# A change to a kernel

A Trainium2 kernel in raw Bass. Each change is traced through the code before it is run; then its result is given, and at the end why.

## The inputs

The reference program's inputs, by name, type and shape:

~~~text
L0_attn_x: float32 [8, 256, 256]
L0_attn_w_qkv: float32 [768, 256]
L0_attn_w_lr: float32 [6, 256]
L0_attn_w_o: float32 [256, 256]
L0_attn_w0: float32 [2, 128, 128]
L0_attn_w1: float32 [2, 128, 128]
L0_attn_w2: float32 [2, 128, 128]
L0_attn_o_norm_w: float32 [128]
L0_ffn_gate_w: float32 [16, 256]
L0_ffn_w13: float32 [16, 352, 256]
L0_ffn_w2: float32 [16, 256, 176]
L0_ffn_sw13: float32 [704, 256]
L0_ffn_sw2: float32 [256, 352]
L0_c: float32 [8, 256]
L0_wmod: float32 [256, 1536]
~~~

## The kernel

This version passes the check below. Parts that the changes do not touch are left out, as marked.

~~~python
import math
import struct
from contextlib import ExitStack
import concourse.bass as bass
from concourse import mybir
F32 = mybir.dt.float32
F32R = mybir.dt.float32r
BF16 = mybir.dt.bfloat16
ALU = mybir.AluOpType
ACT = mybir.ActivationFunctionType
AX = mybir.AxisListType
P = 128
B, L, D = 8, 256, 256
T = B * L
NT = T // P
TPB = L // P
BLK = 512
NBLK = T // BLK
KC = D // P
NH, HD = 2, 128
QKV = 3 * D
NLR = 3 * NH
NMAT = B * NH * 3
MPG = BLK // P
NGRP = NMAT // MPG
E, I, TOPK = 16, 176, 6
IS = 2 * I
ROWS = E * I + IS
CH = -(-ROWS // P)
CPG = 5
NWG = CH // CPG
SPLITS = 3
CROWS = E + 1
WCOLS = KC * 2 * P + D
LN_EPS = 1e-5
L2_EPS = 1e-5
BASE_LR = 0.01
BASE_LR_INV = BASE_LR + math.log(-math.expm1(-BASE_LR))
NS_COEFFS = [(4.0848, -6.8946, 2.927), (3.9505, -6.3029, 2.6377), (3.7418, -5.5913, 2.3037),
# ... lines 40 to 45 stand in the diff
    return struct.unpack("<f", struct.pack("<I", bits))[0]
NS = [tuple(as_bf16(v) for v in abc) for abc in NS_COEFFS]
def build(nc, x_d, c_d, wmod_d, qkvw_d, w02_d, w1_d, wnat_d, wo_d, onw_d, gate_d, sel_d, ident_d, moew_d, out_d):
    ctx = ExitStack()
    with ctx:
# ... lines 51 to 53 left out
        def region(nbytes):
            at = top[0]
# ... lines 56 to 58 left out
        def at(name, shape, dt, offset):
            return nc.alloc_sbuf_tensor_at(name, shape, dt, offset=offset)
        def sb(name, shape, dt):
            n = 1
            for s in shape[1:]:
                n *= s
            return at(name, shape, dt, region(n * (2 if dt == BF16 else 4)))
        K16 = T * 2 * 4
        R_x = region(K16)
        R_q = region(K16)
        R_k = region(K16)
        R_v = region(K16)
        R_qT = region(K16)
# ... lines 72 to 77 stand in the diff
        x = at("x", [P, NT, D], F32, R_x)
        qk = at("qk", [P, 2 * NH, NT, P], F32, R_q)
        v = at("v", [P, NH, NT, P], F32, R_v)
        qT = at("qT", [P, NH, T], F32, R_qT)
        kT = at("kT", [P, NH, T], F32, R_kT)
        vT = at("vT", [P, NH, T], F32, R_vT)
        h1T = at("h1T", [P, KC, T], F32, R_dw)
# ... lines 85 to 94 stand in the diff
        wlo = [at("wlo0", [P, CPG, WCOLS], F32R, R_v), at("wlo1", [P, CPG, WCOLS], F32R, R_x)]
        def carve(start, names):
            made, where = [], start
            for name, shape, dt in names:
                n = 2 if dt == BF16 else 4
                for s in shape[1:]:
                    n *= s
                made.append(at(name, shape, dt, where))
                where += (n + 31) // 32 * 32
            return made, where
        (wmod, xn, sq, ohot, garow, gaab, gasg), end = carve(R_tmp, [
            ("wmod", [P, KC, 6 * D], F32), ("xn", [P, 4, D], F32), ("sq", [P, 2, BLK], F32), ("ohot", [B, B, P], F32),
            ("garow", [B, D], F32), ("gaab", [B, D], F32), ("gasg", [B, D], F32)])
        assert end <= R_wo
        (qkvw,), end = carve(R_qT, [("qkvw", [P, KC, QKV + NLR], F32)])
        assert end <= R_kT
        (woT, wnat), end = carve(end, [("woT", [P, NH, D], F32), ("wnat", [P, 6, P], F32)])
        assert end <= R_kT
        names = [(f"{n}{i}", [P, 4, P], F32) for i in range(2) for n in ("s_", "hid", "dhb", "dgb", "kl0", "kl2", "vl1")]
        tb, end = carve(R_tmp, names + [("sg", [P, 4, P], F32), ("u", [P, 4, P], F32)])
# ... lines 115 to 133 stand in the diff
        identb = sb("identb", [P, P], BF16)
        aI = sb("aI", [P, NS_STEPS, P], BF16)
        ones = sb("ones", [P, P], F32)
        w02 = sb("w02", [P, NH, 2 * P], F32)
        w1s = sb("w1s", [P, NH, P], F32)
        gatew = sb("gatew", [P, KC, E], F32)
        sel = sb("sel", [SPLITS * CROWS, CH, P], BF16)
        c3T = sb("c3T", [SPLITS * CROWS, T], BF16)
        cT = sb("cT", [P, KC, B], F32)
        scT = sb("scT", [P, KC, B], F32)
        modc = sb("modc", [P, 6, KC, B], F32)
# ... lines 145 to 147 left out
        eps = sb("eps", [P, 1], F32)
        zero = sb("zero", [P, 1], F32)
        wss = sb("wss", [P, 6], F32)
# ... lines 151 to 156 stand in the diff
        lra = sb("lra", [P, NT, NLR], F32)
        lrs = sb("lrs", [P, NT, NLR], F32)
        lrq = sb("lrq", [P, NT, NLR], F32)
        lrp = sb("lrp", [P, NT, NLR], F32)
        lr = sb("lr", [P, NT, NLR], F32)
        fss = sb("fss", [P, NMAT], F32)
# ... lines 163 to 169 stand in the diff
        mx = sb("mx", [P, NT], F32)
        sm = sb("sm", [P, NT], F32)
        junk = sb("junk", [P, P], F32)
        banks = [ctx.enter_context(nc.psum_tensor(f"ps{i}", [P, 2 * BLK], F32)) for i in range(4)]
        def bank(i):
            return banks[i // 2][:, (i % 2) * BLK:(i % 2 + 1) * BLK]
        S = {n: sem(n) for n in (
            "ld_x0", "ld_x1", "ld_mod", "ld_qkv", "ld_c", "ld_wn", "ld_w", "ld_sel", "ld_raw0", "ld_raw1", "st_out",
            "const", "silu_c", "mod_ps", "mod_sb", "mod_ok", "ohot_ok", "ga_ps", "ga_sb", "ga_ok", "gb_ps", "gb_done", "wn_ss",
            "stat1", "stat", "sd", "rs_ok", "xn_ok", "tr_ps", "h1_ok",
            "qkv_ps", "qk_sb", "v_sb", "sq_ok", "ss_ok", "nrm", "nrm_ok", "sc_k", "sc_q", "at_ps", "at_sb_a", "at_sb_v",
            "lr_z", "lr_e", "lr_c", "lr_ok",
# ... lines 182 to 190 stand in the diff
        def bc(ap, n):
            return ap.to_broadcast(list(ap.shape[:-1]) + [n])
# ... lines 193 to 202 left out
        def c3_ps(blk):
            return bank(4 + blk % 2).bitcast(BF16)[0:SPLITS * CROWS, 0:BLK]
# ... lines 205 to 223 left out
        def _(po):
# ... lines 225 to 228 left out
            for t in range(NT):
                q_t = qk[:, 0:NH, t, :]
                po.tensor_tensor(q_t, q_t, bc(rn[:, 0:NH, t:t + 1], P), ALU.mult).then_inc(S["sc_q"], 1)
            po.wait_ge(S["lr_ok"], 1)
            po.wait_ge(S["sc_k"], NT)
            for b in range(B):
                i, t = b % 2, b * TPB
                if b >= 2:
                    po.wait_ge(S["dw_ps"], b - 1)
                for h in range(NH):
                    for dst, j in ((kl0, 0), (kl2, 2)):
                        out = dst[i][:, :, :].rearrange("p (t h) d -> p t h d", h=NH)[:, :, h, :]
                        po.tensor_tensor(out, qk[:, NH + h, t:t + TPB, :], bc(lr[:, t:t + TPB, 3 * h + j:3 * h + j + 1], P),
# ... lines 242 to 248 stand in the diff
                        po.wait_ge(S["x_init"], NGRP)
# ... lines 250 to 256 stand in the diff
                po.tensor_copy(whi[wg % 2][:, c, :], raw[:, j % 2, :]).then_inc(S["w_hi"], 1)
# ... lines 258 to 263 stand in the diff
            ac.dma_start(ident[:, :], ident_d).then_inc(S["ld_qkv"], 16)
            ac.dma_start(qkvw[:, :, :], qkvw_d).then_inc(S["ld_qkv"], 16)
            ac.wait_ge(S["const"], 3)
            ac.wait_ge(S["ld_c"], 16)
            ac.activation(scT[:, :, :], cT[:, :, :], ACT.Silu, bias=zero[:, :]).then_inc(S["silu_c"], 1)
            ac.wait_ge(S["ld_wn"], 48)
            for m in range(6):
                if m:
                    ac.wait_ge(S["wn_ss"], m)
                ac.activation(junk[:, :], wnat[:, m, :], ACT.Square, bias=zero[:, :], accum_out=wss[:, m:m + 1]).then_inc(S["wn_ss"], 1)
            ac.wait_ge(S["wn_ss"], 6)
            ac.activation(wss[:, :], wss[:, :], ACT.Sqrt, bias=zero[:, :]).then_inc(S["wn_ss"], 1)
# ... lines 276 to 278 left out
            for n in range(NBLK * KC):
                blk, c = divmod(n, KC)
                ac.wait_ge(S["tr_ps"], n + 1)
                for i in range(BLK // L):
                    b = blk * (BLK // L) + i
                    ac.activation(h1T[:, c, b * L:(b + 1) * L], bank(n % 4)[:, i * L:(i + 1) * L], ACT.Identity,
                                  scale=modc[:, CA, c, b:b + 1], bias=modc[:, SA, c, b:b + 1]).then_inc(S["h1_ok"], 1)
            for t in range(NT):
                ac.wait_ge(S["qkv_ps"], t + 1)
                ac.activation(qk[:, :, t, :], bank(4 + t % 2).rearrange("p (a d) -> p a d", d=P), ACT.Silu,
                              bias=zero[:, :]).then_inc(S["qk_sb"], 1)
                ac.activation(v[:, :, t, :], bank(6 + t % 2)[:, 0:NH * HD].rearrange("p (a d) -> p a d", d=P), ACT.Silu,
                              bias=zero[:, :]).then_inc(S["v_sb"], 1)
# ... lines 292 to 315 left out
            for b in range(B):
# ... lines 317 to 323 left out
                for tl in range(TPB):
                    for h in range(NH):
                        ac.activation(vl1[i][:, tl * NH + h, :], v[:, h, t + tl, :], ACT.Copy,
                                      scale=lr[:, t + tl, 3 * h + 1:3 * h + 2]).then_inc(S["b_vl"], 1)
# ... lines 328 to 336 left out
            for g in range(NGRP):
                ac.wait_ge(S["t_ps"], g + 1)
                ac.activation(XT[:, g * MPG:(g + 1) * MPG, :], xt_ps(g), ACT.Copy).then_inc(S["t_sb"], 1)
            for r in range(NGRP * NS_STEPS + 2):
                n = r
                if n < NGRP * NS_STEPS:
# ... lines 343 to 345 left out
                    ac.activation(Ar[:, n % 2, :], bank(n % 2), ACT.Copy, scale=NS[n // NGRP][1]).then_inc(S["a_sb"], 1)
                n = r - 2
                if n >= 0:
                    g = n % NGRP
# ... lines 350 to 397 stand in the diff
                ac.wait_ge(S["c3_ps"], blk + 1)
                ac.activation(c3T[:, blk * BLK:(blk + 1) * BLK], c3_ps(blk), ACT.Copy).then_inc(S["c3T_ok"], 1)
            NU = NWG * NBLK * CPG
            def high(n):
                ac.wait_ge(S["e_p"], n + 1)
                if n >= 3:
                    ac.wait_ge(S["e_dn"], n - 2)
                ac.activation(ahi[:, n % 3, :], pm[:, n % 3, :], ACT.Copy).then_inc(S["e_hi"], 1)
            for n in range(NU):
                ac.wait_ge(S["e_up"], n + 1)
# ... lines 408 to 414 left out
        def _(pe_):
            mm = pe_.matmul
# ... lines 417 to 485 left out
            for b in range(B):
# ... lines 487 to 492 left out
                for tl in range(TPB):
                    for h in range(NH):
                        tok = (b * TPB + tl) * P
# ... lines 496 to 502 left out
            pe_.wait_ge(S["f_ss"], NMAT)
            mm(bank(0)[:, 0:NMAT], ones[:, :], fss[:, :], start=True, stop=True).then_inc(S["f_ps"], 1)
            pe_.wait_ge(S["dw_sb"], NH * B)
            for g in range(NGRP):
                pe_.wait_ge(S["x_init"], g + 1)
                if g >= 2:
                    pe_.wait_ge(S["t_sb"], g - 1)
                for a in range(MPG):
# ... lines 511 to 517 stand in the diff
                    pe_.wait_ge(S["t_sb"], n + 1)
                    if n >= 2:
                        pe_.wait_ge(S["a_sb"], n - 1)
                    elif n == 0:
                        pe_.wait_ge(S["f_sd"], 1)
                    for a in range(MPG):
# ... lines 524 to 548 left out
                if 0 <= n < NR - NGRP:
                    g, m = n % NGRP, NGRP + n
                    pe_.wait_ge(S["x_sb"], n + 1)
                    pe_.wait_ge(S["t_sb"], m - 1)
# ... lines 553 to 652 stand in the diff
                pe_.wait_ge(S["e_lo"], n + 1)
                if c == 0 and n:
                    pe_.wait_ge(S["y_acc"], 2 * KC * (n // CPG))
                for f in range(KC):
                    cols = slice(KC * 2 * P + f * P, KC * 2 * P + (f + 1) * P)
                    hi, lo = whi[wg % 2][:, c, cols], wlo[wg % 2][:, c, cols]
# ... lines 659 to 689 stand in the diff
                ve.tensor_scalar(aI[:, k, :], ident[:, :], NS[k][0], None, ALU.mult).then_inc(S["const"], 1)
            ve.tensor_copy(ohot[:, :, :], bc(ident[0:B, 0:B].rearrange("p (b o) -> p b o", o=1), P)).then_inc(S["ohot_ok"], 1)
            for t in range(NT):
                if t % 8 == 0:
                    ve.wait_ge(S["ld_x0" if t == 0 else "ld_x1"], 16)
                ve.bn_stats(st[:, t, :], x[:, t, :]).then_inc(S["stat1"], 1)
            for t in range(NT):
                ve.wait_ge(S["stat1"], t + 1)
                ve.bn_aggr(mv[:, t, :], st[:, t, :]).then_inc(S["stat"], 1)
            ve.wait_ge(S["mod_ps"], 1)
            ve.tensor_copy(modc[:, :, :, :], bank(4)[:, 0:6 * KC * B].rearrange("p (j c b) -> p j c b", j=6, c=KC)).then_inc(S["mod_sb"], 1)
# ... lines 701 to 775 left out
            for b in range(B):
# ... lines 777 to 790 left out
                ve.tensor_tensor(dgb[i][:, :, :], dgb[i][:, :, :], dh_ps(i), ALU.mult).then_inc(S["b_dg"], 1)
# ... lines 792 to 795 left out
            ve.tensor_scalar(fnb[:, :], fnb[:, :], 1e-7, None, ALU.add).then_inc(S["f_b"], 1)
            ve.wait_ge(S["f_b"], 1)
            ve.reciprocal(finv[:, :], fnb[:, :]).then_inc(S["f_inv"], 1)
            ve.wait_ge(S["f_inv"], 1)
            for g in range(NGRP):
# ... lines 801 to 807 stand in the diff
                    if n >= 2:
                        ve.wait_ge(S["x_ps"], n - 1)
                    _, b_, c_ = NS[n // NGRP]
                    ve.scalar_tensor_tensor(out=Br[:, n % 2, :], in0=bank(2 + n % 2), scalar=c_ / (b_ * b_), in1=Ar[:, n % 2, :],
                                            op0=ALU.mult, op1=ALU.add).then_inc(S["b_sb"], 1)
                n = r - 3
                if 0 <= n < NR - NGRP:
# ... lines 815 to 879 stand in the diff
            def rstep(ins):
                nonlocal n_r
# ... lines 882 to 888 stand in the diff
            rstep(ve.tensor_reduce(sm[:, :], ex[:, :, :], AX.X, ALU.add))
            rstep(ve.reciprocal(sm[:, :], sm[:, :]))
            rstep(ve.tensor_tensor(pe[:, :, 0:E], ex[:, :, :], col(sm), ALU.mult))
            rstep(ve.memset(pe[:, :, E:E + 2], -1.0))
            for t in range(NT):
                ins = ve.max(top8[:, t, :], pe[:, t, 0:E])
# ... lines 895 to 911 left out
            ve.tensor_copy(c3[:, :, 2 * CROWS:2 * CROWS + E], r2[:, :, :]).then_inc(S["c3_ok"], 1)
            NU = NWG * NBLK * CPG
            def low(n):
# ... lines 915 to 917 left out
                ve.tensor_tensor(alo[:, n % 2, :], pm[:, n % 3, :], ahi[:, n % 3, :].bitcast(F32), ALU.subtract).then_inc(S["e_lo"], 1)
            def add_y(q):
                blk = q % NBLK
                ve.wait_ge(S["e_dn"], (q + 1) * CPG)
                for c in range(KC):
                    for i in range(BLK // L):
                        b = blk * (BLK // L) + i
# ... lines 925 to 931 stand in the diff
                if n < NU:
                    ve.wait_ge(S["e_sg"], n + 1)
                    if n >= 2:
                        ve.wait_ge(S["e_p"], n - 1)
                    ve.tensor_tensor(am[:, n % 2, :], sgm[:, n % 2, :], bank(2 + n % 2), ALU.mult).then_inc(S["e_a"], 1)
# ... lines 937 to 939 left out
                    ve.tensor_tensor(pm[:, n % 3, :], am[:, n % 2, :], bank(4 + n % 2), ALU.mult).then_inc(S["e_p"], 1)
                if 1 <= n <= NU:
                    low(n - 1)
def kernel(**inputs):
# ... lines 944 to 955 left out
    down = np.concatenate([a["L0_ffn_w2"].transpose(0, 2, 1).reshape(E * I, D), a["L0_ffn_sw2"].T, pad])
# ... lines 957 to 961 left out
    sel = np.zeros((SPLITS * CROWS, CH * P), np.float32)
# ... lines 963 to 986 left out
~~~

## The check

Each version is built for the chip and then run in the instruction-level simulator with its race detector on. The run must end, and the outputs must be finite and agree with the reference within bounds. A version can fail by a data race, a semaphore race, a deadlock, NaN or inf, wrong values, a read of memory that it has not written, or a refusal by the build. The simulator fills memory that was never written with NaN and refuses most reads of bytes that still belong to an earlier tile. The race detector takes semaphore waits and drains, with what follows from them, as order. Queue order serves between TensorE's matmuls and transposes, except in the row-tile case below; on another engine it does not order a compute instruction's write after an earlier compute instruction's read, whatever the distance. It also counts as data races, when nothing orders them, two engines on one PSUM bank and 32-partition quadrant, reads included; two matmuls from different row tiles of one tiling mode into one bank and quadrant; and two Pool instructions in which different Q7 cores both read or both write the same 16 partitions, the cores being counted from each operand's start partition. A wait on an engine's compute instruction covers its earlier compute instructions. Most reads of SBUF or PSUM bytes last written under another tensor's name are refused, padding included.

## Change 1, to the kernel above

~~~diff
--- before.py
+++ after.py
@@ -40,6 +40,7 @@
              (2.8769, -3.1427, 1.2046), (2.8366, -3.0525, 1.2012)]
 NS_STEPS = len(NS_COEFFS)
 SA, CA, GA, SB_, CB, GB = range(6)
+LG0 = BLK // 4
 def as_bf16(v):
     bits = struct.unpack("<I", struct.pack("<f", v))[0]
     bits = (bits + 0x7FFF + ((bits >> 16) & 1)) & 0xFFFF0000
@@ -72,6 +73,7 @@
         R_kT = region(K16)
         R_vT = region(K16)
         R_dw = region(NMAT * P * 4)
+        R_x1T = R_kT + NMAT * P * 4
         R_tmp = region(32768)
         R_wo = region(B * NH * D * 4)
         assert R_k == R_q + K16 and R_vT == R_kT + K16
@@ -85,10 +87,10 @@
         dw = at("dw", [P, NMAT, P], F32, R_dw)
         X = at("X", [P, NMAT, P], BF16, R_q)
         WT = at("WT", [P, NMAT, P], F32, R_kT)
-        oT = at("oT", [P, NH, T], F32, R_dw)
         h2T = at("h2T", [P, KC, T], F32, R_qT)
-        x1T = at("x1T", [P, KC, T], F32, R_kT)
-        h2hi = at("h2hi", [P, KC, T], F32R, R_vT)
+        x1T = at("x1T", [P, KC, T], F32, R_x1T)
+        h2hi = at("h2hi", [P, KC, T], F32R, R_x1T + K16)
+        assert R_x1T + 2 * K16 == R_dw + NMAT * P * 4
         h2lo = at("h2lo", [P, KC, T], F32R, R_q)
         wog = at("wog", [P, B, NH, D], F32, R_wo)
         whi = [at("whi0", [P, CPG, WCOLS], F32R, R_k), at("whi1", [P, CPG, WCOLS], F32R, R_wo)]
@@ -115,19 +117,20 @@
         assert end <= R_wo
         s_sb, hid, dhb, dgb, kl0, kl2, vl1 = ([tb[i], tb[7 + i]] for i in range(7))
         sg, u = tb[14], tb[15]
-        (XT, Ar, Br, wsq), end = carve(R_tmp, [
-            ("XT", [P, NMAT, P], BF16), ("Ar", [P, 2, BLK], BF16), ("Br", [P, 2, BLK], BF16), ("wsq", [P, 2, BLK], F32)])
+        (XT, Ar, Br), end = carve(R_tmp, [
+            ("XT", [P, NMAT, P], BF16), ("Ar", [P, 2, BLK], BF16), ("Br", [P, 2, BLK], BF16)])
         assert end <= R_wo
-        (g_sb, gh, osq), end = carve(R_tmp, [
-            ("g_sb", [P, 2, NH, L], F32), ("gh", [P, 2, NH, L], F32), ("osq", [P, 2, NH, L], F32)])
+        (g_sb, gh, osq, oT), end = carve(R_tmp, [
+            ("g_sb", [P, 2, NH, L], F32), ("gh", [P, 2, NH, L], F32), ("osq", [P, 2, NH, L], F32), ("oT", [P, 2, NH, L], F32)])
+        assert end <= R_tmp + 20480
         (ex, pe, top8, rep, msk, cmb, r1, r2, c3), end = carve(R_tmp, [
             ("ex", [P, NT, E], F32), ("pe", [P, NT, E + 2], F32), ("top8", [P, NT, 8], F32),
             ("rep", [P, NT, E + 2], F32), ("msk", [P, NT, E], F32), ("cmb", [P, NT, E], F32),
             ("r1", [P, NT, E], F32), ("r2", [P, NT, E], F32), ("c3", [P, NT, SPLITS * CROWS], BF16)])
-        (sgm, am, pm, ahi, alo), end = carve(R_dw, [
+        (sgm, am, pm, ahi, alo), end = carve(R_kT, [
             ("sgm", [P, 2, BLK], F32), ("am", [P, 2, BLK], F32), ("pm", [P, 3, BLK], F32)] + [
             ("ahi", [P, 3, BLK], F32R), ("alo", [P, 2, BLK], F32R)])
-        assert end <= R_tmp
+        assert end <= R_x1T
         (raw,), end = carve(R_tmp + 20480, [("raw", [P, 2, WCOLS], F32)])
         assert end <= R_wo
         ident = sb("ident", [P, P], F32)
@@ -151,6 +154,7 @@
         st = sb("st", [P, NT, 6], F32)
         mv = sb("mv", [P, NT, 2], F32)
         rstd = sb("rstd", [P, NT], F32)
+        var2 = sb("var2", [P, NT], F32)
         ss = sb("ss", [P, 2 * NH, NT], F32)
         rn = sb("rn", [P, 2 * NH, NT], F32)
         lrz = sb("lrz", [P, NT, NLR], F32)
@@ -163,7 +167,11 @@
         fnb = sb("fnb", [P, NMAT], BF16)
         finv = sb("finv", [P, NMAT], F32)
         rows = sb("rows", [P, NMAT], F32)
-        rows2 = sb("rows2", [P, NMAT], F32)
+        rowsn = sb("rowsn", [P, NMAT], F32)
+        rowsi = sb("rowsi", [P, NMAT], F32)
+        half = sb("half", [P, 6], F32)
+        mhalf = sb("mhalf", [P, 4], F32)
+        mone = sb("mone", [P, 6], F32)
         wsc = sb("wsc", [P, B, 6], F32)
         oss = sb("oss", [P, NT * NH], F32)
         rr = sb("rr", [P, NT * NH], F32)
@@ -182,9 +190,9 @@
             "up_ps", "sig", "b_sg", "b_u", "b_ds", "b_dhb", "b_hid", "b_t", "b_dg", "b_kl", "b_vl", "dw_ps", "dw_sb",
             "xb_ok", "f_ss",
             "f_ps", "f_sd", "f_b", "f_inv", "x_init", "t_ps", "t_sb", "a_ps", "a_sb", "b_ps", "b_sb", "x_ps", "x_sb",
-            "w_ok", "wt_ps", "wt_sb", "wsq_ok", "rss_ps", "rss_sd", "rss_v", "w_scale",
-            "gh_ps", "g_ok", "gh_ok", "o_ps", "o_ok", "osq_ok", "oss_ps", "oss_sd", "rr_ok", "y_ps", "x1a", "x1_ok",
-            "x1t_ps", "x1t_ok", "stat2", "sd2", "rs2_ok", "xn2_ok", "tr2_ps", "h2_ok", "hi_ok", "lo_ok",
+            "w_ok", "wt_ps", "wt_sb", "rss_ok", "ws_chain", "w_scale",
+            "gh_ps", "g_ok", "gh_ok", "o_ps", "o_ok", "osq_ok", "oss_ps", "oss_v", "rr_ok", "y_ps", "x1a", "x1_ok",
+            "x1t_ps", "x1t_ok", "stat2", "agg2", "var2", "rs2_ok", "xn2_ok", "tr2_ps", "h2_ok", "hi_ok", "lo_ok",
             "lg_ps", "rt", "rt_ex", "c3_ok", "c3_ps", "c3T_ok",
             "w_hi", "w_prep", "e_up", "e_sg", "e_a", "e_p", "e_hi", "e_lo", "e_dn", "y_acc")}
         block = ctx.enter_context(nc.Block())
@@ -242,7 +250,7 @@
                                          ALU.mult).then_inc(S["b_kl"], 1)
                 po.wait_ge(S["b_u"], b + 1)
                 po.tensor_tensor(u[:, :, :], s_sb[i][:, :, :], u[:, :, :], ALU.subtract).then_inc(S["b_ds"], 1)
-            for j in range(CH):
+            def split_weights(j):
                 wg, c = divmod(j, CPG)
                 if c == 0:
                     if wg == 0:
@@ -250,7 +258,7 @@
                         po.wait_ge(S["dw_ps"], B)
                     elif wg == 1:
                         po.wait_ge(S["y_ps"], NT)
-                        po.wait_ge(S["tr2_ps"], NBLK * KC)
+                        po.wait_ge(S["tr2_ps"], B)
                     else:
                         po.wait_ge(S["e_dn"], (wg - 1) * NBLK * CPG)
                 po.wait_ge(S[f"ld_raw{j % 2}"], 16 * (j // 2 + 1))
@@ -258,6 +266,39 @@
                 po.wait_ge(S["w_hi"], j + 1)
                 po.tensor_tensor(wlo[wg % 2][:, c, :], raw[:, j % 2, :], whi[wg % 2][:, c, :].bitcast(F32),
                                  ALU.subtract).then_inc(S["w_prep"], 1)
+            for j in range(CPG):
+                split_weights(j)
+            for g in range(NGRP):
+                po.wait_ge(S["x_sb"], NGRP * (NS_STEPS - 1) + g + 1)
+                wv = dw[:, g * MPG:(g + 1) * MPG, :]
+                po.tensor_tensor(wv, wv, X[:, g * MPG:(g + 1) * MPG, :], ALU.add).then_inc(S["w_ok"], 1)
+            def row_scales(b):
+                m = slice(6 * b, 6 * b + 6)
+                po.wait_ge(S["rss_ok"], 6 * (b + 1))
+                po.tensor_tensor(rowsn[:, m], rows[:, m], half[:, :], ALU.pow).then_inc(S["ws_chain"], 1)
+                po.wait_ge(S["ws_chain"], 3 * b + 1)
+                po.tensor_scalar(rowsi[:, m], rowsn[:, m], L2_EPS, None, ALU.add).then_inc(S["ws_chain"], 1)
+                po.wait_ge(S["ws_chain"], 3 * b + 2)
+                po.tensor_tensor(rowsn[:, m], rowsi[:, m], mone[:, :], ALU.pow).then_inc(S["ws_chain"], 1)
+                po.wait_ge(S["ws_chain"], 3 * b + 3)
+                po.tensor_tensor(wsc[:, b, :], rowsn[:, m], wss[:, :], ALU.mult).then_inc(S["w_scale"], 1)
+            po.wait_ge(S["const"], 6)
+            po.wait_ge(S["wn_ss"], 7)
+            row_scales(0)
+            row_scales(1)
+            for s in range(B + 1):
+                b = s - 1
+                if b >= 0:
+                    po.wait_ge(S["oss_v"], b + 1)
+                    po.tensor_tensor(rr[:, 4 * b:4 * b + 4], oss[:, 4 * b:4 * b + 4], mhalf[:, :], ALU.pow).then_inc(S["rr_ok"], 1)
+                if s + 2 < B:
+                    row_scales(s + 2)
+                if b >= 0:
+                    t = TPB * b
+                    po.wait_ge(S["var2"], b + 1)
+                    po.tensor_tensor(rstd[:, t:t + TPB], var2[:, t:t + TPB], mhalf[:, 0:TPB], ALU.pow).then_inc(S["rs2_ok"], 1)
+            for j in range(CPG, CH):
+                split_weights(j)
         @block.scalar
         def _(ac):
             ac.dma_start(x[:, 0:NT // 2, :], x_d[:, 0:NT // 2, :]).then_inc(S["ld_x0"], 16)
@@ -350,48 +391,48 @@
                     ac.wait_ge(S["x_ps"], n + 1)
                     ac.activation(X[:, g * MPG:(g + 1) * MPG, :], bank(4 + n % 2).rearrange("p (a d) -> p a d", d=P),
                                   ACT.Copy).then_inc(S["x_sb"], 1)
-            for g in range(NGRP):
-                ac.wait_ge(S["wt_sb"], g + 1)
-                if g >= 2:
-                    ac.wait_ge(S["rss_ps"], g - 1)
-                ac.activation(wsq[:, g % 2, :].rearrange("p (a d) -> p a d", d=P), WT[:, g * MPG:(g + 1) * MPG, :],
-                              ACT.Square, bias=zero[:, :]).then_inc(S["wsq_ok"], 1)
-            ac.wait_ge(S["rss_ps"], NGRP)
-            ac.activation(rows[:, :], bank(0)[:, 0:NMAT], ACT.Sqrt, bias=zero[:, :]).then_inc(S["rss_sd"], 1)
-            ac.wait_ge(S["w_scale"], 1)
-            def squares(b):
-                ac.wait_ge(S["o_ok"], NH * (b + 1))
-                if b >= 2:
-                    ac.wait_ge(S["oss_ps"], b - 1)
-                ac.activation(osq[:, b % 2, :, :], oT[:, :, b * L:(b + 1) * L], ACT.Square, bias=zero[:, :]).then_inc(S["osq_ok"], 1)
-            for b in range(B):
-                ac.wait_ge(S["gh_ps"], b + 1)
-                if b >= 2:
-                    ac.wait_ge(S["gh_ok"], NH * (b - 1))
-                for h in range(NH):
-                    ac.activation(g_sb[:, b % 2, h, :], bank(b % 2)[:, h * L:(h + 1) * L], ACT.Silu,
-                                  scale=wsc[:, b, 3 * h:3 * h + 1], bias=zero[:, :]).then_inc(S["g_ok"], 1)
-                if b >= 1:
-                    squares(b - 1)
-            squares(B - 1)
-            ac.wait_ge(S["oss_ps"], B)
-            ac.activation(oss[:, :], bank(6)[:, 0:NT * NH], ACT.Sqrt, scale=1.0 / HD, bias=eps[:, :]).then_inc(S["oss_sd"], 1)
-            for n in range(NBLK * KC):
-                blk, c = divmod(n, KC)
-                ac.wait_ge(S["x1t_ps"], n + 1)
-                ac.activation(x1T[:, c, blk * BLK:(blk + 1) * BLK], bank(4 + n % 2), ACT.Copy).then_inc(S["x1t_ok"], 1)
-            ac.wait_ge(S["stat2"], 2 * NT)
-            ac.activation(rstd[:, :], mv[:, :, 1], ACT.Sqrt, bias=eps[:, :]).then_inc(S["sd2"], 1)
-            for n in range(NBLK * KC):
-                blk, c = divmod(n, KC)
-                ac.wait_ge(S["tr2_ps"], n + 1)
-                for i in range(BLK // L):
-                    b = blk * (BLK // L) + i
-                    ac.activation(h2T[:, c, b * L:(b + 1) * L], bank(n % 4)[:, i * L:(i + 1) * L], ACT.Identity,
-                                  scale=modc[:, CB, c, b:b + 1], bias=modc[:, SB_, c, b:b + 1]).then_inc(S["h2_ok"], 1)
-                ac.wait_ge(S["h2_ok"], 2 * (n + 1))
-                ac.activation(h2hi[:, c, blk * BLK:(blk + 1) * BLK], h2T[:, c, blk * BLK:(blk + 1) * BLK],
-                              ACT.Copy).then_inc(S["hi_ok"], 1)
+            def row_squares(b):
+                ac.wait_ge(S["w_ok"], (6 * b + 5) // MPG + 1)
+                for m in range(6 * b, 6 * b + 6):
+                    if m:
+                        ac.wait_ge(S["rss_ok"], m)
+                    ac.activation(junk[:, :], dw[:, m, :], ACT.Square, bias=zero[:, :], accum_out=rows[:, m:m + 1]).then_inc(S["rss_ok"], 1)
+            row_squares(0)
+            row_squares(1)
+            for s in range(B + 3):
+                b = s - 1
+                if 0 <= b < B:
+                    ac.wait_ge(S["o_ok"], NH * (b + 1))
+                    if b >= 2:
+                        ac.wait_ge(S["oss_ps"], b - 1)
+                    ac.activation(osq[:, b % 2, :, :], oT[:, b % 2, :, :], ACT.Square, bias=zero[:, :]).then_inc(S["osq_ok"], 1)
+                b = s
+                if b < B:
+                    ac.wait_ge(S["gh_ps"], b + 1)
+                    ac.wait_ge(S["w_scale"], b + 1)
+                    if b >= 2:
+                        ac.wait_ge(S["gh_ok"], NH * (b - 1))
+                    for h in range(NH):
+                        ac.activation(g_sb[:, b % 2, h, :], bank(2)[:, h * L:(h + 1) * L], ACT.Silu,
+                                      scale=wsc[:, b, 3 * h:3 * h + 1], bias=zero[:, :]).then_inc(S["g_ok"], 1)
+                b = s - 3
+                if b >= 0:
+                    tok = slice(b * L, (b + 1) * L)
+                    ac.wait_ge(S["tr2_ps"], b + 1)
+                    ac.wait_ge(S["wt_ps"], NGRP)
+                    for c in range(KC):
+                        ac.activation(h2T[:, c, tok], bank(1)[:, c * L:(c + 1) * L], ACT.Identity,
+                                      scale=modc[:, CB, c, b:b + 1], bias=modc[:, SB_, c, b:b + 1]).then_inc(S["h2_ok"], 1)
+                    ac.wait_ge(S["h2_ok"], KC * (b + 1))
+                    ac.activation(h2hi[:, :, tok], h2T[:, :, tok], ACT.Copy).then_inc(S["hi_ok"], 1)
+                for b in (2 * s + 2, 2 * s + 3):
+                    if b < B:
+                        row_squares(b)
+                b = s - 2
+                if 0 <= b < B:
+                    ac.wait_ge(S["x1t_ps"], b + 1)
+                    ac.wait_ge(S["rss_ok"], NMAT)
+                    ac.activation(x1T[:, :, b * L:(b + 1) * L], bank(6).rearrange("p (c t) -> p c t", c=KC), ACT.Copy).then_inc(S["x1t_ok"], 1)
             ac.wait_ge(S["rt"], 2)
             ac.activation(ex[:, :, :], ex[:, :, :], ACT.Exp, bias=zero[:, :]).then_inc(S["rt_ex"], 1)
             for blk in range(NBLK):
@@ -511,7 +552,7 @@
                     last = pe_.transpose(xt_ps(g)[:, a, :], X[:, g * MPG + a, :], identb[:, :])
                 last.then_inc(S["t_ps"], 1)
             NR = NGRP * NS_STEPS
-            for r in range(NR + 3):
+            for r in range(NR + 4):
                 n = r
                 if n < NR:
                     g = n % NGRP
@@ -553,100 +594,82 @@
                     for a in range(MPG):
                         last = pe_.transpose(xt_ps(m)[:, a, :], X[:, g * MPG + a, :], identb[:, :])
                     last.then_inc(S["t_ps"], 1)
-            def row_norms(g):
-                pe_.wait_ge(S["wsq_ok"], g + 1)
-                for a in range(MPG):
-                    m = g * MPG + a
-                    last = mm(bank(0)[:, m:m + 1], wsq[:, g % 2, a * P:(a + 1) * P], ones[:, 0:1], start=True, stop=True)
-                last.then_inc(S["rss_ps"], 1)
-            for g in range(NGRP):
-                pe_.wait_ge(S["w_ok"], g + 1)
-                if g >= 4:
-                    pe_.wait_ge(S["wt_sb"], g - 3)
-                elif g >= 2:
-                    pe_.wait_ge(S["x_sb"], NR)
-                else:
-                    pe_.wait_ge(S["t_sb"], NR)
-                for a in range(MPG):
-                    last = pe_.transpose(bank([6, 7, 4, 5][g % 4])[:, a * P:(a + 1) * P], dw[:, g * MPG + a, :], ident[:, :])
-                last.then_inc(S["wt_ps"], 1)
-                if g >= 2:
-                    row_norms(g - 2)
-            row_norms(NGRP - 2)
-            row_norms(NGRP - 1)
-            pe_.wait_ge(S["rss_sd"], 1)
+                n = r - 4
+                if n >= NR - NGRP:
+                    g = n % NGRP
+                    pe_.wait_ge(S["w_ok"], g + 1)
+                    if g >= 2:
+                        pe_.wait_ge(S["wt_sb"], g - 1)
+                    else:
+                        pe_.wait_ge(S["t_sb"], NR)
+                    for a in range(MPG):
+                        last = pe_.transpose(bank(6 + g % 2)[:, a * P:(a + 1) * P], dw[:, g * MPG + a, :], ident[:, :])
+                    last.then_inc(S["wt_ps"], 1)
+            pe_.wait_ge(S["x_sb"], NR)
             pe_.wait_ge(S["wt_sb"], NGRP)
-            def outputs(b):
-                pe_.wait_ge(S["gh_ok"], NH * (b + 1))
-                if b >= 2:
-                    pe_.wait_ge(S["o_ok"], NH * (b - 1))
-                for h in range(NH):
-                    last = mm(bank(4 + b % 2)[:, h * L:(h + 1) * L], WT[:, b * 6 + 3 * h + 1, :], gh[:, b % 2, h, :], start=True, stop=True)
-                last.then_inc(S["o_ps"], 1)
-            def out_squares(b):
-                pe_.wait_ge(S["osq_ok"], b + 1)
-                for tl in range(TPB):
+            for s in range(B + 4):
+                b = s - 1
+                if 0 <= b < B:
+                    pe_.wait_ge(S["gh_ok"], NH * (b + 1))
+                    if b >= 1:
+                        pe_.wait_ge(S["o_ok"], NH * b)
                     for h in range(NH):
-                        col = (b * TPB + tl) * NH + h
-                        last = mm(bank(6)[:, col:col + 1], osq[:, b % 2, h, tl * P:(tl + 1) * P], ones[:, 0:1], start=True, stop=True)
-                last.then_inc(S["oss_ps"], 1)
-            for b in range(B + 2):
+                        last = mm(bank(4)[:, h * L:(h + 1) * L], WT[:, b * 6 + 3 * h + 1, :], gh[:, b % 2, h, :], start=True, stop=True)
+                    last.then_inc(S["o_ps"], 1)
+                b = s
                 if b < B:
-                    if b >= 2:
-                        pe_.wait_ge(S["gh_ok"], NH * (b - 1))
+                    if b >= 1:
+                        pe_.wait_ge(S["gh_ok"], NH * b)
                     for h in range(NH):
-                        for o, j in ((bank(b % 2), 0), (bank(2 + b % 2), 2)):
+                        for o, j in ((bank(2), 0), (bank(3), 2)):
                             last = mm(o[:, h * L:(h + 1) * L], WT[:, b * 6 + 3 * h + j, :], qT[:, h, b * L:(b + 1) * L], start=True, stop=True)
                     last.then_inc(S["gh_ps"], 1)
-                if 1 <= b <= B:
-                    outputs(b - 1)
-                if b >= 2:
-                    out_squares(b - 2)
-            def x1_turned(blk):
-                pe_.wait_ge(S["x1_ok"], 4 * (blk + 1))
-                for c in range(KC):
-                    n = blk * KC + c
-                    if n >= 2:
-                        pe_.wait_ge(S["x1t_ok"], n - 1)
-                    for i in range(4):
-                        last = pe_.transpose(bank(4 + n % 2)[:, i * P:(i + 1) * P], x[:, blk * 4 + i, c * P:(c + 1) * P], ident[:, :])
+                b = s - 2
+                if 0 <= b < B:
+                    pe_.wait_ge(S["x1_ok"], TPB * (b + 1))
+                    if b >= 1:
+                        pe_.wait_ge(S["x1t_ok"], b)
+                    for c in range(KC):
+                        for tl in range(TPB):
+                            last = pe_.transpose(bank(6)[:, c * L + tl * P:c * L + (tl + 1) * P], x[:, b * TPB + tl, c * P:(c + 1) * P], ident[:, :])
                     last.then_inc(S["x1t_ps"], 1)
-            pe_.wait_ge(S["o_ok"], NH * B)
-            for t in range(NT):
-                if t >= 4:
-                    pe_.wait_ge(S["x1_ok"], t - 3)
-                for h in range(NH):
-                    last = mm(bank(t % 4)[:, h * D:(h + 1) * D], oT[:, h, t * P:(t + 1) * P], wog[:, t // TPB, h, :], start=True, stop=True)
-                last.then_inc(S["y_ps"], 1)
-                if t % 4 == 3 and t > 4:
-                    x1_turned(t // 4 - 1)
-            x1_turned(NBLK - 1)
-            pe_.wait_ge(S["x1_ok"], NT)
-            for n in range(NBLK * KC):
-                blk, c = divmod(n, KC)
-                pe_.wait_ge(S["xn2_ok"], 4 * (blk + 1))
-                if n >= 4:
-                    pe_.wait_ge(S["h2_ok"], 2 * (n - 3))
-                for i in range(4):
-                    last = pe_.transpose(bank(n % 4)[:, i * P:(i + 1) * P], x[:, blk * 4 + i, c * P:(c + 1) * P], ident[:, :])
-                last.then_inc(S["tr2_ps"], 1)
-            for t in range(NT):
-                if t % 4 == 0:
-                    pe_.wait_ge(S["h2_ok"], 4 * (t // 4 + 1))
-                for c in range(KC):
-                    last = mm(bank(7)[:, t * E:(t + 1) * E], h2T[:, c, t * P:(t + 1) * P], gatew[:, c, :], start=(c == 0), stop=(c == KC - 1))
-            last.then_inc(S["lg_ps"], 1)
-            pe_.wait_ge(S["c3_ok"], 1)
-            pe_.wait_ge(S["x1t_ok"], NBLK * KC)
-            for blk in range(NBLK):
-                if blk >= 2:
-                    pe_.wait_ge(S["c3T_ok"], blk - 1)
-                for i in range(4):
-                    last = pe_.transpose(c3_ps(blk)[:, i * P:(i + 1) * P], c3[:, blk * 4 + i, :], identb[:, :])
-                last.then_inc(S["c3_ps"], 1)
-            pe_.wait_ge(S["c3T_ok"], NBLK)
-            pe_.wait_ge(S["rt"], 1)
-            pe_.wait_ge(S["ld_sel"], 16)
+                b = s - 4
+                if b >= 0:
+                    pe_.wait_ge(S["h2_ok"], KC * (b + 1))
+                    if 1 <= s - 1 < B:
+                        pe_.wait_ge(S["oss_v"], s - 1)
+                    for t in range(b * TPB, (b + 1) * TPB):
+                        for c in range(KC):
+                            last = mm(bank(7)[:, LG0 + t * E:LG0 + (t + 1) * E], h2T[:, c, t * P:(t + 1) * P], gatew[:, c, :], start=(c == 0), stop=(c == KC - 1))
+                    last.then_inc(S["lg_ps"], 1)
+                b = s - 1
+                if 0 <= b < B:
+                    pe_.wait_ge(S["osq_ok"], b + 1)
+                    if b >= 1:
+                        pe_.wait_ge(S["oss_v"], b)
+                    for tl in range(TPB):
+                        for h in range(NH):
+                            col = (b * TPB + tl) * NH + h
+                            last = mm(bank(7)[:, col:col + 1], osq[:, b % 2, h, tl * P:(tl + 1) * P], ones[:, 0:1], start=True, stop=True)
+                    last.then_inc(S["oss_ps"], 1)
+                    pe_.wait_ge(S["o_ok"], NH * (b + 1))
+                    for tl in range(TPB):
+                        t = b * TPB + tl
+                        if b >= 1:
+                            pe_.wait_ge(S["x1_ok"], t - 1)
+                        for h in range(NH):
+                            last = mm(bank(5 * tl)[:, h * D:(h + 1) * D], oT[:, b % 2, h, tl * P:(tl + 1) * P], wog[:, b, h, :], start=True, stop=True)
+                        last.then_inc(S["y_ps"], 1)
+                b = s - 2
+                if 0 <= b < B:
+                    pe_.wait_ge(S["xn2_ok"], TPB * (b + 1))
+                    if b >= 1:
+                        pe_.wait_ge(S["h2_ok"], KC * b)
+                    for c in range(KC):
+                        for tl in range(TPB):
+                            last = pe_.transpose(bank(1)[:, c * L + tl * P:c * L + (tl + 1) * P], x[:, b * TPB + tl, c * P:(c + 1) * P], ident[:, :])
+                    last.then_inc(S["tr2_ps"], 1)
+            pe_.wait_ge(S["x1t_ok"], B)
             NU = NWG * NBLK * CPG
             def down(n):
                 wg, blk, c = n // (NBLK * CPG), n // CPG % NBLK, n % CPG
@@ -659,31 +682,51 @@
                     for k, (w_, a_) in enumerate(((hi, ahi[:, n % 3, :]), (lo, ahi[:, n % 3, :]), (hi, alo[:, n % 2, :]))):
                         last = mm(bank(6 + f), w_, a_, start=(c == 0 and k == 0), stop=(c == CPG - 1 and k == 2))
                 last.then_inc(S["e_dn"], 1)
-            for n in range(NU + 2):
+            def up(n):
+                wg, blk, c = n // (NBLK * CPG), n // CPG % NBLK, n % CPG
+                tok = slice(blk * BLK, (blk + 1) * BLK)
+                if blk == 0:
+                    pe_.wait_ge(S["w_prep"], wg * CPG + c + 1)
+                if wg == 0 and c == 0:
+                    pe_.wait_ge(S["lo_ok"], BLK // L * (blk + 1))
+                if n >= 2:
+                    pe_.wait_ge(S["e_p"], n - 1)
+                for part in range(2):
+                    o = bank(2 * part + n % 2)
+                    for kc in range(KC):
+                        cols = slice(kc * 2 * P + part * P, kc * 2 * P + (part + 1) * P)
+                        hi, lo = whi[wg % 2][:, c, cols], wlo[wg % 2][:, c, cols]
+                        for k, (w_, a_) in enumerate(((hi, h2hi), (lo, h2hi), (hi, h2lo))):
+                            mm(o, w_, a_[:, kc, tok], start=(kc == 0 and k == 0), stop=(kc == KC - 1 and k == 2))
+            def combine(n):
+                wg, blk, c = n // (NBLK * CPG), n // CPG % NBLK, n % CPG
+                mm(bank(4 + n % 2), sel[:, wg * CPG + c, :], c3T[:, blk * BLK:(blk + 1) * BLK], start=True, stop=True).then_inc(S["e_up"], 1)
+            up(0)
+            up(1)
+            pe_.wait_ge(S["c3_ok"], 1)
+            for blk in range(NBLK):
+                if blk >= 2:
+                    pe_.wait_ge(S["c3T_ok"], blk - 1)
+                for i in range(4):
+                    last = pe_.transpose(c3_ps(blk)[:, i * P:(i + 1) * P], c3[:, blk * 4 + i, :], identb[:, :])
+                last.then_inc(S["c3_ps"], 1)
+            pe_.wait_ge(S["c3T_ok"], NBLK)
+            pe_.wait_ge(S["ld_sel"], 16)
+            combine(0)
+            combine(1)
+            for n in range(2, NU + 2):
                 if n < NU:
-                    wg, blk, c = n // (NBLK * CPG), n // CPG % NBLK, n % CPG
-                    tok = slice(blk * BLK, (blk + 1) * BLK)
-                    if blk == 0:
-                        pe_.wait_ge(S["w_prep"], wg * CPG + c + 1)
-                    if wg == 0 and c == 0:
-                        pe_.wait_ge(S["lo_ok"], KC * (blk + 1))
-                    if n >= 2:
-                        pe_.wait_ge(S["e_p"], n - 1)
-                    for part in range(2):
-                        o = bank(2 * part + n % 2)
-                        for kc in range(KC):
-                            cols = slice(kc * 2 * P + part * P, kc * 2 * P + (part + 1) * P)
-                            hi, lo = whi[wg % 2][:, c, cols], wlo[wg % 2][:, c, cols]
-                            for k, (w_, a_) in enumerate(((hi, h2hi), (lo, h2hi), (hi, h2lo))):
-                                mm(o, w_, a_[:, kc, tok], start=(kc == 0 and k == 0), stop=(kc == KC - 1 and k == 2))
-                    mm(bank(4 + n % 2), sel[:, wg * CPG + c, :], c3T[:, tok], start=True, stop=True).then_inc(S["e_up"], 1)
-                if n >= 2:
-                    down(n - 2)
+                    up(n)
+                    combine(n)
+                down(n - 2)
         @block.vector
         def _(ve):
             ve.memset(zero[:, :], 0.0).then_inc(S["const"], 1)
             ve.memset(eps[:, :], LN_EPS).then_inc(S["const"], 1)
             ve.memset(ones[:, :], 1.0).then_inc(S["const"], 1)
+            ve.memset(half[:, :], 0.5).then_inc(S["const"], 1)
+            ve.memset(mhalf[:, :], -0.5).then_inc(S["const"], 1)
+            ve.memset(mone[:, :], -1.0).then_inc(S["const"], 1)
             ve.wait_ge(S["ld_qkv"], 32)
             ve.tensor_copy(identb[:, :], ident[:, :]).then_inc(S["const"], 1)
             for k in range(NS_STEPS):
@@ -801,7 +844,7 @@
                 Xg = X[:, g * MPG:(g + 1) * MPG, :]
                 ve.tensor_tensor(Xg, Xg, bc(finv[:, g * MPG:(g + 1) * MPG].rearrange("p (a o) -> p a o", o=1), P), ALU.mult).then_inc(S["x_init"], 1)
             NR = NGRP * NS_STEPS
-            for r in range(NR + 3):
+            for r in range(NR + 5):
                 n = r - 1
                 if 0 <= n < NR:
                     ve.wait_ge(S["b_ps"], n + 1)
@@ -815,65 +858,63 @@
                     g, m = n % NGRP, NGRP + n
                     ve.wait_ge(S["t_ps"], m + 1)
                     ve.tensor_copy(XT[:, g * MPG:(g + 1) * MPG, :], xt_ps(m)).then_inc(S["t_sb"], 1)
-                elif n >= NR - NGRP:
+                n = r - 5
+                if n >= NR - NGRP:
                     g = n % NGRP
-                    ve.wait_ge(S["x_sb"], n + 1)
-                    wv = dw[:, g * MPG:(g + 1) * MPG, :]
-                    ve.tensor_tensor(wv, wv, X[:, g * MPG:(g + 1) * MPG, :], ALU.add).then_inc(S["w_ok"], 1)
-            for g in range(NGRP):
-                ve.wait_ge(S["wt_ps"], g + 1)
-                ve.tensor_copy(WT[:, g * MPG:(g + 1) * MPG, :], bank([6, 7, 4, 5][g % 4]).rearrange("p (a d) -> p a d", d=P)).then_inc(S["wt_sb"], 1)
-            ve.wait_ge(S["rss_sd"], 1)
-            ve.tensor_scalar(rows[:, :], rows[:, :], L2_EPS, None, ALU.add).then_inc(S["rss_v"], 1)
-            ve.wait_ge(S["rss_v"], 1)
-            ve.reciprocal(rows2[:, :], rows[:, :]).then_inc(S["rss_v"], 1)
-            ve.wait_ge(S["rss_v"], 2)
-            ve.wait_ge(S["wn_ss"], 7)
-            ve.tensor_tensor(wsc[:, :, :], rows2[:, :].rearrange("p (b j) -> p b j", j=6),
-                             wss[:, :].rearrange("p (o j) -> p o j", o=1).to_broadcast([P, B, 6]), ALU.mult).then_inc(S["w_scale"], 1)
-            ve.wait_ge(S["w_scale"], 1)
-            def o_out(b):
-                ve.wait_ge(S["o_ps"], b + 1)
-                for h in range(NH):
-                    ve.tensor_scalar(oT[:, h, b * L:(b + 1) * L], bank(4 + b % 2)[:, h * L:(h + 1) * L], wsc[:, b, 3 * h + 1:3 * h + 2],
-                                     None, ALU.mult).then_inc(S["o_ok"], 1)
-            for b in range(B):
-                ve.wait_ge(S["g_ok"], NH * (b + 1))
-                if b >= 2:
-                    ve.wait_ge(S["o_ps"], b - 1)
-                for h in range(NH):
-                    ve.scalar_tensor_tensor(out=gh[:, b % 2, h, :], in0=bank(2 + b % 2)[:, h * L:(h + 1) * L], scalar=wsc[:, b, 3 * h + 2:3 * h + 3],
-                                            in1=g_sb[:, b % 2, h, :], op0=ALU.mult, op1=ALU.mult).then_inc(S["gh_ok"], 1)
-                if b >= 1:
-                    o_out(b - 1)
-            o_out(B - 1)
-            ve.wait_ge(S["oss_sd"], 1)
-            ve.reciprocal(rr[:, :], oss[:, :]).then_inc(S["rr_ok"], 1)
-            ve.wait_ge(S["rr_ok"], 1)
-            for t in range(NT):
-                ve.wait_ge(S["y_ps"], t + 1)
-                ve.scalar_tensor_tensor(out=x[:, t, :], in0=bank(t % 4)[:, 0:D], scalar=rr[:, t * NH:t * NH + 1], in1=x[:, t, :],
-                                        op0=ALU.mult, op1=ALU.add).then_inc(S["x1a"], 1)
-                ve.wait_ge(S["x1a"], t + 1)
-                ve.scalar_tensor_tensor(out=x[:, t, :], in0=bank(t % 4)[:, D:2 * D], scalar=rr[:, t * NH + 1:t * NH + 2], in1=x[:, t, :],
-                                        op0=ALU.mult, op1=ALU.add).then_inc(S["x1_ok"], 1)
-                ve.wait_ge(S["x1_ok"], t + 1)
-                ve.bn_stats(st[:, t, :], x[:, t, :]).then_inc(S["stat2"], 1)
-            for t in range(NT):
-                ve.wait_ge(S["stat2"], NT)
-                ve.bn_aggr(mv[:, t, :], st[:, t, :]).then_inc(S["stat2"], 1)
-            ve.wait_ge(S["sd2"], 1)
-            ve.reciprocal(rstd[:, :], rstd[:, :]).then_inc(S["rs2_ok"], 1)
-            ve.wait_ge(S["rs2_ok"], 1)
-            ve.wait_ge(S["x1t_ps"], NBLK * KC)
-            for t in range(NT):
-                ve.tensor_scalar(x[:, t, :], x[:, t, :], mv[:, t, 0:1], rstd[:, t:t + 1], ALU.subtract, ALU.mult).then_inc(S["xn2_ok"], 1)
-            for n in range(NBLK * KC):
-                blk, c = divmod(n, KC)
-                ve.wait_ge(S["hi_ok"], n + 1)
-                tok = slice(blk * BLK, (blk + 1) * BLK)
-                ve.tensor_tensor(h2lo[:, c, tok], h2T[:, c, tok], h2hi[:, c, tok].bitcast(F32), ALU.subtract).then_inc(S["lo_ok"], 1)
-            lg = bank(7)[:, 0:NT * E].rearrange("p (t e) -> p t e", e=E)
+                    ve.wait_ge(S["wt_ps"], g + 1)
+                    ve.tensor_copy(WT[:, g * MPG:(g + 1) * MPG, :], bank(6 + g % 2).rearrange("p (a d) -> p a d", d=P)).then_inc(S["wt_sb"], 1)
+            for s in range(B + 3):
+                b = s - 1
+                if 0 <= b < B:
+                    ve.wait_ge(S["o_ps"], b + 1)
+                    if b >= 2:
+                        ve.wait_ge(S["y_ps"], TPB * (b - 1))
+                    for h in range(NH):
+                        ve.tensor_scalar(oT[:, b % 2, h, :], bank(4)[:, h * L:(h + 1) * L], wsc[:, b, 3 * h + 1:3 * h + 2],
+                                         None, ALU.mult).then_inc(S["o_ok"], 1)
+                b = s
+                if b < B:
+                    ve.wait_ge(S["w_scale"], b + 1)
+                    if b >= 2:
+                        ve.wait_ge(S["o_ps"], b - 1)
+                    for h in range(NH):
+                        ve.wait_ge(S["g_ok"], NH * b + h + 1)
+                        ve.scalar_tensor_tensor(out=gh[:, b % 2, h, :], in0=bank(3)[:, h * L:(h + 1) * L], scalar=wsc[:, b, 3 * h + 2:3 * h + 3],
+                                                in1=g_sb[:, b % 2, h, :], op0=ALU.mult, op1=ALU.mult).then_inc(S["gh_ok"], 1)
+                b = s - 1
+                if 0 <= b < B:
+                    cols = slice(4 * b, 4 * b + 4)
+                    ve.wait_ge(S["oss_ps"], b + 1)
+                    ve.tensor_scalar(oss[:, cols], bank(7)[:, cols], 1.0 / HD, LN_EPS, ALU.mult, ALU.add).then_inc(S["oss_v"], 1)
+                b = s - 2
+                if 0 <= b < B:
+                    ve.wait_ge(S["rs2_ok"], b + 1)
+                    ve.wait_ge(S["x1t_ps"], b + 1)
+                    for t in range(b * TPB, (b + 1) * TPB):
+                        ve.tensor_scalar(x[:, t, :], x[:, t, :], mv[:, t, 0:1], rstd[:, t:t + 1], ALU.subtract, ALU.mult).then_inc(S["xn2_ok"], 1)
+                b = s - 1
+                if 0 <= b < B:
+                    ve.wait_ge(S["rr_ok"], b + 1)
+                    tiles = range(b * TPB, (b + 1) * TPB)
+                    for h, done in enumerate(("x1a", "x1_ok")):
+                        for t in tiles:
+                            ve.wait_ge(S["y_ps"] if h == 0 else S["x1a"], t + 1)
+                            ve.scalar_tensor_tensor(out=x[:, t, :], in0=bank(5 * (t % TPB))[:, h * D:(h + 1) * D], scalar=rr[:, t * NH + h:t * NH + h + 1],
+                                                    in1=x[:, t, :], op0=ALU.mult, op1=ALU.add).then_inc(S[done], 1)
+                    for t in tiles:
+                        ve.wait_ge(S["x1_ok"], t + 1)
+                        ve.bn_stats(st[:, t, :], x[:, t, :]).then_inc(S["stat2"], 1)
+                    for t in tiles:
+                        ve.wait_ge(S["stat2"], t + 1)
+                        ve.bn_aggr(mv[:, t, :], st[:, t, :]).then_inc(S["agg2"], 1)
+                    ve.wait_ge(S["agg2"], TPB * (b + 1))
+                    ve.tensor_scalar(var2[:, b * TPB:(b + 1) * TPB], mv[:, b * TPB:(b + 1) * TPB, 1], LN_EPS, None, ALU.add).then_inc(S["var2"], 1)
+                b = s - 3
+                if b >= 0:
+                    ve.wait_ge(S["hi_ok"], b + 1)
+                    tok = slice(b * L, (b + 1) * L)
+                    ve.tensor_tensor(h2lo[:, :, tok], h2T[:, :, tok], h2hi[:, :, tok].bitcast(F32), ALU.subtract).then_inc(S["lo_ok"], 1)
+            lg = bank(7)[:, LG0:LG0 + NT * E].rearrange("p (t e) -> p t e", e=E)
             def col(ap):
                 return bc(ap[:, :].rearrange("p (t o) -> p t o", o=1), E)
             n_r = 0
@@ -882,7 +923,7 @@
                 n_r += 1
                 ins.then_inc(S["rt"], 1)
                 ve.wait_ge(S["rt"], n_r)
-            ve.wait_ge(S["lg_ps"], 1)
+            ve.wait_ge(S["lg_ps"], B)
             rstep(ve.tensor_reduce(mx[:, :], lg, AX.X, ALU.max))
             rstep(ve.tensor_tensor(ex[:, :, :], lg, col(mx), ALU.subtract))
             ve.wait_ge(S["rt_ex"], 1)
@@ -925,7 +966,7 @@
                         y = x1T[:, c, b * L:(b + 1) * L]
                         ve.scalar_tensor_tensor(out=y, in0=bank(6 + c)[:, i * L:(i + 1) * L], scalar=modc[:, GB, c, b:b + 1], in1=y,
                                                 op0=ALU.mult, op1=ALU.add).then_inc(S["y_acc"], 1)
-            ve.wait_ge(S["x1t_ok"], NBLK * KC)
+            ve.wait_ge(S["x1t_ok"], B)
             for n in range(NU + 3):
                 if n >= 3 and (n - 3) % CPG == CPG - 1:
                     add_y((n - 3) // CPG)
~~~

### Trace

1. Hunks in order.
- `LG0 = 128`: column offset in bank 7.
- `R_x1T = R_kT + 24576`.
- `x1T`, `h2hi` move there; full-size `oT` goes.
- `wsq` goes; two-slot `oT` in `R_tmp`; `sgm`..`alo` move to `R_kT`.
- New `var2`, `rowsn`, `rowsi`, `half`, `mhalf`, `mone`.
- Six semaphores removed, five added.
- Pool: `split_weights`, `tr2_ps` threshold `B`; the `dw += X` add, `row_scales`, `rr`, `rstd` by `ALU.pow`.
- ScalarE: `row_squares`; per-batch loop on banks 2, 1, 6.
- TensorE: `dw` transposes inside the iteration loop (banks 6, 7); per-batch loop on banks 0 to 7; `up(0)`, `up(1)` hoisted.
- VectorE: three more `const` increments; `WT` copies; per-batch loop; `lg_ps`, `x1t_ok` thresholds `B`.

2. `const`. The new order is zero, eps, ones (3), half, mhalf, mone (6), `identb` (7), `aI` (8 to 12). `ac.wait_ge(S["const"], 3)` and Pool's wait for 6 name the right memsets. Any other `const` waits would stand in left-out lines. Does a now-short count expose `identb` or `aI`? TensorE waits `x_init`, a later VectorE instruction, before the `X` transposes, and that covers both.

3. Aliases from `R_kT`. `WT` is 0..24576, `dw` 32768..57344, `x1T` 24576..40960, `h2hi` 40960..57344, so the assert holds. Is `dw` dead when they are written? `row_squares` runs 0, 1, then 2, 3 at s=0, 4, 5 at s=1, 6, 7 at s=2, all before the first `x1T` copy at s=2. That copy waits `rss_ok` 48 and `x1t_ps` 1, which follows all `dw` transposes on TensorE. `row_squares(7)` waits `w_ok` 47//4+1 = 12, covering Pool's last add. `h2hi` first comes at s=3, behind the same waits. `sgm`..`alo` take 12×2048 = 24576 bytes, ending at `R_x1T`; the printed first writes hang on `e_up`, after the last `WT` read.

4. Other aliases. `h2T[:, c, tok]` overlays `qT[:, h, tok]` of the same batch only; `tr2_ps` b+1 follows that batch's `qT` matmuls. `h2lo` overlays `X`; `hi_ok` carries ScalarE's `w_ok` 12. `g_sb`, `gh`, `osq`, `oT` fill 16384 bytes over `XT`, `Ar`, `Br`; `pe_.wait_ge(S["x_sb"], NR)` precedes the first `gh_ps`. `ex`..`c3` overlay them after `lg_ps` 8, issued at s=11, behind every reader. `wlo1` over `x` waits `tr2_ps` 8, the last of eight increments. SBUF growth is a few hundred bytes; part of the list is left out.

5. Iteration tail. Pool's add g waits `x_sb` 49+g. TensorE at r=52 (g=0) waits `w_ok` 1 and `t_sb` 60 (12 ScalarE plus 48 VectorE copies, the last at r=50). VectorE copies g=0 at its r=53; TensorE needs `wt_sb` 1 at r=54. The last: g=11 at TensorE r=63, VectorE r=64, both in range. Pool first runs five splits, which wait `x_init`, `dw_ps` and `ld_raw`; the lines issuing the raw loads are left out. The printed waits form no cycle.

6. Bank 7. VectorE reads columns 4b..4b+4 after `oss_ps` b+1; TensorE writes logits at 128..384. At s=4 batches 0..2 have been issued and the logits wait `oss_v` 3; at s=8, `oss_v` 7. At s=9 the condition `s - 1 < B` fails, while batch 7's sums were written at s=8. Can the logit matmul collide with that read? Earlier in s=9, b=7 runs `pe_.wait_ge(S["x1_ok"], TPB * (b + 1))` = 16, and VectorE issues those instructions after `oss_v` 8. That wait covers the read. The sum matmuls wait `oss_v` b. Each logit group's two matmuls are adjacent, so no `start=True` falls inside a group; the Trainium skill, PSUM — Partial Sum Buffer, states that the first matmul clears bits, not data.

7. Remaining banks.
- Banks 2, 3: `gh_ok` 2b; each VectorE op waited its `g_ok`, so both readers are done.
- Bank 4: `o_ok` 2b.
- Bank 0, t=2b: `x1_ok` 2b-1 is tile 2b-2's second read. Bank 5, t=2b+1: `x1_ok` 2b is tile 2b-1.
- Bank 6: `x1t_ok` b, first use behind `wt_sb` 12. Bank 1: `h2_ok` 2b.
- `up(0)`, `up(1)` write banks 0..3 after `x1_ok` 16, `gh_ok` 16, `h2_ok` 16 (s=11); they wait `w_prep` 1, 2 and `lo_ok` 2.
- `c3_ps` banks 4, 5 follow `o_ok` 16 and `x1_ok` 16.
- The dropped `rt` wait: `c3_ok` is a later VectorE instruction and guards bank 7 for `down(0)`.

8. Slots and same-engine order. `oT` slot b%2 waits `y_ps` 2(b-1); for b=2 that is batch 0, whose matmuls follow `osq_ok` 1. `g_sb`, `gh`, `osq` wait `gh_ok` 2(b-1), `o_ps` b-1, `oss_ps` b-1. `junk` is chained by `rss_ok` m. `rowsn` is rewritten after `ws_chain` 3b+2, its reader. The in-place normalisation of `x` waits `rs2_ok` (through `var2`, covering `bn_stats`) and `x1t_ps`. Pool operands all start at partition 0, in SBUF.

9. Progress by hand. s=0: TensorE `gh_ps` 1, ScalarE needs `w_scale` 1 from the prologue, VectorE gives `gh_ok` 2. s=1: `o_ps` 1, `o_ok` 2, `osq_ok` 1, `gh_ps` 2, `gh_ok` 4, `oss_ps` 1, `oss_v` 1, `rr_ok` 1, `y_ps` 2, `x1_ok` 2, `var2` 1; Pool's `row_scales(3)` needs `rss_ok` 24 from ScalarE s=0, then `rs2_ok` 1. s=2: `x1t_ps` 1, `oss_ps` 2, `xn2_ok` 2, `tr2_ps` 1, `x1t_ok` 1. s=3: TensorE's final wait `h2_ok` 2 comes from ScalarE s=3, which needs only `o_ok` 6, `gh_ps` 4, `w_scale` 4. End: `tr2_ps` 8 at s=9, `hi_ok` and `lo_ok` 8 at s=10, `lg_ps` 8 at s=11. Every wait has an earlier producer.

10. Values. The old matmul gave, per partition p, the sum over k of `WT[k,p]²`, which is `dw[p,m,k]²` summed along the free axis, as `accum_out` now gives. Power 0.5, plus `L2_EPS`, power -1, times `wss` repeats the old chain. `(s/HD + eps)^-0.5` and `(var + eps)^-0.5` equal the old root and reciprocal; bases are positive, shapes 6, 4 and 2 match. Whether Pool's `tensor_tensor` accepts `ALU.pow`, the Trainium skill does not say; this stays open.

11. Weighing. The printed lines show no unordered access, cycle or stale read. The open risks are a build refusal of `ALU.pow` on Pool and the unprinted raw-load waits; neither is shown to fail. The riskiest new access is the logit write into bank 7 at s=9, closed by `pe_.wait_ge(S["x1_ok"], TPB * (b + 1))`. The version is expected to pass.

Verdict before the run: it passes the check (chance of passing: 70 in 100).

### Result

The version passed the check.

## Why change 1 passed

A near version failed with a data race:

~~~text
PsumBankConflict: PSUM bank conflict (core 0): Activation READ(ps2) and the earlier DVE READ(ps2) both use PSUM bank 4, partitions 0-31, and nothing orders them: the earlier instruction is DVE instruction #360 and engine Activation is only synchronized with DVE instructions through #358.
[cut]
~~~

From that version to this one:

~~~diff
--- before.py
+++ after.py
@@ -403,10 +403,8 @@
                 b = s - 1
                 if 0 <= b < B:
-                    ac.wait_ge(S["o_ps"], b + 1)
+                    ac.wait_ge(S["o_ok"], NH * (b + 1))
                     if b >= 2:
                         ac.wait_ge(S["oss_ps"], b - 1)
-                    for h in range(NH):
-                        ac.activation(osq[:, b % 2, h, :], bank(4)[:, h * L:(h + 1) * L], ACT.Square,
-                                      scale=wsc[:, b, 3 * h + 1:3 * h + 2], bias=zero[:, :]).then_inc(S["osq_ok"], 1)
+                    ac.activation(osq[:, b % 2, :, :], oT[:, b % 2, :, :], ACT.Square, bias=zero[:, :]).then_inc(S["osq_ok"], 1)
                 b = s
                 if b < B:
@@ -616,5 +614,4 @@
                     if b >= 1:
                         pe_.wait_ge(S["o_ok"], NH * b)
-                        pe_.wait_ge(S["osq_ok"], NH * b)
                     for h in range(NH):
                         last = mm(bank(4)[:, h * L:(h + 1) * L], WT[:, b * 6 + 3 * h + 1, :], gh[:, b % 2, h, :], start=True, stop=True)
@@ -648,5 +645,5 @@
                 b = s - 1
                 if 0 <= b < B:
-                    pe_.wait_ge(S["osq_ok"], NH * (b + 1))
+                    pe_.wait_ge(S["osq_ok"], b + 1)
                     if b >= 1:
                         pe_.wait_ge(S["oss_v"], b)
~~~

Bank 4 holds the output matmul of each batch, and two engines need its values: VectorE for `oT`, ScalarE for the squares. In this version's per-batch loop only VectorE reads the bank; ScalarE waits `ac.wait_ge(S["o_ok"], NH * (b + 1))` and squares `oT[:, b % 2, :, :]` from SBUF. One reader per batch also makes TensorE's `pe_.wait_ge(S["o_ok"], NH * b)` enough before the bank is rewritten.

In the near version ScalarE waited `o_ps` b+1, and `oss_ps` b-1 from b=2 on, but not `o_ok`, and read `bank(4)` itself, while VectorE's `tensor_scalar` into `oT` read `bank(4)` behind the same `o_ps` count. `bank(4)` is the first half of `ps2`, the tensor in the message, which reports an Activation read and an earlier DVE read on bank 4, partitions 0-31, with nothing ordering them. DVE instruction #360 is likely one of the `oT` reads; the message does not name it.

The rule comes from the check and from the Trainium skill, PSUM — Partial Sum Buffer: two engines on one bank and quadrant collide, reads against reads included, and readers mostly get wrong data. The simulator pass settles nothing about the chip; `ALU.pow` on Pool there is not run.

The trace in hindsight. Steps 6 to 8 decided it, closing each bank and slot by a wait. Step 7's "Bank 4: `o_ok` 2b" holds because VectorE is the only reader in that loop; the trace never said so and never weighed ScalarE's `o_ok` wait as a guard, though that is where the near version broke. Step 9 is false in one word, "only": before `h2_ok` 2, ScalarE at s=3 also waits `oss_ps` 1, `gh_ok` 4, `tr2_ps` 1 and `wt_ps` 12. All four are reached in earlier rounds, so its conclusion stands. The result settles step 10's doubt, since the build accepted `ALU.pow` on Pool, and step 5's doubt over the raw loads. Steps 3, 4 and 5 rested partly on left-out lines: the first `sgm` write, the SBUF list, the raw loads.

To carry over. When a change moves work onto fixed PSUM banks, list every engine that reads each bank, not only the writer and one reader: two engines released by the same matmul semaphore are unordered with each other. A second engine can wait on the first reader, or read its SBUF copy behind that reader's semaphore.
